# Two-hop graph aggregation, layer normalisation and top-two mixture-of-experts feed-forward

A Trainium2 kernel in raw Bass, and a series of changes to it. Each change is traced through the code, then its result is given.

The kernel normalises 6250 rows of 256 values, runs two hops of weighted neighbour sums over 62 chunks of 26 edge tiles, then routes every row to two of 16 experts and combines their outputs into `out`. In a hop GpSimd gathers source rows into the 26 slots of `rows`, the vector engine builds selection matrices in `sel`, the tensor engine sums them into `win[b]`, and Activation stores each window to `h_rows`. Token tiles of 104 rows, 61 in all with 10 rows in the last, are mostly interleaved with the second hop, and 113 expert steps of 128 slots follow. A separate slow path handles the edges tile by tile when `slow_i` is set. Each engine runs its own stream, and semaphores with cumulative thresholds order them, most buffers being doubled by the index b.

## The inputs

The reference program's inputs, by name, type and shape:

~~~text
x: float32 [6250, 256]
src: int32 [206250]
dst: int32 [206250]
edge_weight: float32 [206250]
L0_gnn_W: float32 [2, 256, 256]
L0_gnn_bias: float32 [256]
L0_ffn_gate_w: float32 [256, 16]
L0_ffn_gate_b: float32 [16]
L0_ffn_w1: float32 [16, 256, 512]
L0_ffn_b1: float32 [16, 512]
L0_ffn_w2: float32 [16, 512, 256]
L0_ffn_b2: float32 [16, 256]
L0_ffn_gamma: float32 [256]
L0_ffn_beta: float32 [256]
~~~

## The kernel

This version passes the check below. Parts that the changes do not touch are left out, as marked.

~~~python
from contextlib import ExitStack
import concourse.bass as bass
from concourse import mybir
ALU = mybir.AluOpType
ACT = mybir.ActivationFunctionType
AX_X = mybir.AxisListType.X
F32 = mybir.dt.float32
I32 = mybir.dt.int32
U32 = mybir.dt.uint32
P = 128
N = 6250
D = 256
DH = D // P
NE = 206250
EPS = 1e-5
CT = 26
CH = 62
CE = CT * P
NEP = CH * CE
SR = CT // 2
NR = N + P + 22
assert NEP >= NE and CH % 2 == 0
LR = 6
LG = 8
LMAIN = P * LR * LG
LTAIL = N - LMAIN
assert 0 < LTAIL <= P
TR = 104
TT = -(-N // TR)
TLAST = N - (TT - 1) * TR
LAG = 4
assert TT % 2 == 1 and CH - LAG == TT - 3
X = 16
F = 512
FH = F // P
CAP = NR
STEPS = (2 * N + X * (P - 1)) // P
SPARE = STEPS - (-(-2 * N // P))
NSLOT = X * CAP + SPARE * P
assert STEPS <= P and STEPS % 2 == 1
ROUND = 8388608.0
FAR = 1000.0
OUT = 65536.0
ETILES = NEP // P
def wait(eng, sem, value):
    if isinstance(value, int) and value <= 0:
        return
    eng.wait_ge(sem, value)
def wait_apart(eng, always, sem, value):
    if not isinstance(value, int):
        value = eng.to_reg(value)
    eng.wait_ge(always, 1)
    wait(eng, sem, value)
def build(nc, x, src, dst, edge_weight, gnn_w, gnn_bias, gate_w, gate_b, w1, b1, w2, b2, gamma, beta, out):
    ctx = ExitStack()
    with ctx:
        def sb(name, shape, dt=F32):
            return ctx.enter_context(nc.sbuf_tensor(name, shape, dt))
        def bank(name):
            return ctx.enter_context(nc.psum_tensor(name, [P, 512], F32))
        def sem(name):
            return ctx.enter_context(nc.semaphore(name))
        def sems(name, n):
            return [sem(f"{name}{i}") for i in range(n)]
        def dram(name, shape, dt=F32):
            return nc.dram_tensor(name, shape, dt).ap()
        xn_rows = dram("xn_rows", (N, D))
        h_rows = [dram("h1_rows", (NR, D)), dram("h2_rows", (NR, D))]
        t_rows = dram("t_rows", (N, D))
        res_rows = dram("res_rows", (N, D))
# ... lines 71 to 83 left out
        PK = NEP // P
# ... lines 85 to 87 left out
        pad_i = sb("pad_i", [1, 3 * P], I32)
        rows = sb("rows", [P, CT, D])
        sel = sb("sel", [P, SR, P])
        kept = sb("kept", [P, 2, D])
        shift = sb("shift", [P, 2, P])
# ... lines 93 to 163 left out
        def part(n):
            taken[0] += n
            return room[:, taken[0] - n:taken[0]]
# ... lines 167 to 247 left out
        tok_t = sem("tok_t")
        tok_out = sems("tok_out", 2)
        t_turned = sem("t_turned")
        t_turned_kept = sem("t_turned_kept")
# ... lines 252 to 254 left out
        tok_ranked = sem("tok_ranked")
        tok_placed = sem("tok_placed")
        tok_scattered = sems("tok_scattered", 2)
        counted = sem("counted")
# ... lines 259 to 274 left out
        y_out = sems("y_out", 2)
        pos_staged = sem("pos_staged")
        y_in = sems("y_in", 2)
        fin_in = sems("fin_in", 2)
        fin_var = sem("fin_var")
        fin_sd = sem("fin_sd")
        fin_scale = sem("fin_scale")
        fin_norm = sem("fin_norm")
        fin_ready = sem("fin_ready")
        out_stored = sems("out_stored", 2)
        block = ctx.enter_context(nc.Block())
        x_main = x[0:LMAIN, :].rearrange("(p r) d -> p r d", p=P)
        xn_main = xn_rows[0:LMAIN, :].rearrange("(p r) d -> p r d", p=P)
        hop_in = [xn_rows, h_rows[0][0:N, :]]
        gate_w_v = gate_w.rearrange("(k p) e -> p k e", p=P)
        gnn_w_v = gnn_w.rearrange("h (k p) d -> p (h k) d", p=P)
        def chunk_view(a, c):
            return a[bass.ds(c * CE, CE)].rearrange("(p j) -> p j", p=P)
        def as_row(a):
            return a.rearrange("(a n) -> a n", a=1)
        def tile_rows(i, r):
            return bass.ds(i * TR, r)
        @block.sync
        def _(sp):
            def load_ln(g, b, m):
                wait(sp, ln_applied, g - 1)
                sp.dma_start(ln_in[b], x_main[:, bass.ds(g * LR, LR), :]).then_inc(ln_loaded[b], 16)
# ... lines 302 to 321 left out
            def load_tokens(i, b, m, r):
                wait(sp, tok_res, i - 1)
                sp.dma_start(x_t[0:r, b, :], x[tile_rows(i, r), :]).then_inc(tok_in[b], 16)
                sp.dma_start(h_t[0:r, b, 0:D], h_rows[0][tile_rows(i, r), :]).then_inc(tok_in[b], 16)
                sp.dma_start(h_t[0:r, b, D:2 * D], h_rows[1][tile_rows(i, r), :]).then_inc(tok_in[b], 16)
            def load_edges(hop, c, b):
                wait(sp, tile_summed, CT * (c + CH * hop - 1))
                sp.dma_start(src_t[b][:], chunk_view(src_pad, c)).then_inc(edges_in[b], 16)
                sp.dma_start(dst_t[b][:], chunk_view(dst_pad, c)).then_inc(edges_in[b], 16)
                sp.dma_start(w_t[b][:], chunk_view(w_pad, c)).then_inc(edges_in[b], 16)
            def load_both(c, b, i, m):
                load_edges(1, c, b)
                wait_apart(sp, consts_ready, window_out, 16 * (CH + c))
                load_tokens(i, b, m, TR)
            sp.wait_ge(slow_known, 1)
            slow = sp.value_load(slow_i[0:1, 0:1], min_val=0, max_val=1)
            with sp.If(slow):
                for hop in range(2):
                    with sp.Fori(0, ETILES) as k:
                        e0 = k * P
                        sp.dma_start(s_src[:], src_pad[bass.ds(e0, P)].rearrange("(p a) -> p a", a=1)).then_inc(slow_loaded[hop][0], 16)
                        sp.dma_start(s_dst[:], dst_pad[bass.ds(e0, P)].rearrange("(p a) -> p a", a=1)).then_inc(slow_loaded[hop][1], 16)
                        sp.dma_start(s_w[:], w_pad[bass.ds(e0, P)].rearrange("(p a) -> p a", a=1)).then_inc(slow_loaded[hop][2], 16)
                        sp.dma_start(s_dst_row, as_row(dst_pad[bass.ds(e0, P)]).partition_broadcast(P)).then_inc(slow_loaded[hop][3], 16)
                        wait_apart(sp, consts_ready, slow_stored[hop], 16 * k + 16)
                load_tokens(0, 0, 0, TR)
                load_tokens(1, 1, 0, TR)
                with sp.Fori(1, TT // 2) as m:
                    load_tokens(2 * m, 0, m, TR)
                    load_tokens(2 * m + 1, 1, m, TR)
            with sp.Else():
                load_edges(0, 0, 0)
                load_edges(0, 1, 1)
                with sp.Fori(1, CH // 2) as q:
                    load_edges(0, 2 * q, 0)
                    load_edges(0, 2 * q + 1, 1)
                with sp.Fori(0, LAG // 2) as q:
# ... lines 359 to 362 left out
                with sp.Fori(LAG // 2 + 1, CH // 2) as q:
                    load_both(2 * q, 0, 2 * q - LAG, q - LAG // 2)
                    load_both(2 * q + 1, 1, 2 * q + 1 - LAG, q - LAG // 2)
                sp.wait_ge(window_out, 16 * 2 * CH)
                load_tokens(TT - 3, 0, TT // 2 - 1, TR)
                load_tokens(TT - 2, 1, TT // 2 - 1, TR)
# ... lines 369 to 383 left out
            def load_slots(s, b):
                at = sp.value_load(step_row[0:1, bass.ds(2 * s, 1)], min_val=0, max_val=NSLOT - P)
                e = sp.value_load(step_row[0:1, bass.ds(2 * s + 1, 1)], min_val=0, max_val=X - 1)
                wait(sp, xs_turned, s - 1)
                sp.dma_start(xs[b], slot_in[bass.ds(at, P), :]).then_inc(slots_in[b], 16)
                wait(sp, up_kept, s - 1)
                sp.dma_start(b1_t[b], b1[bass.ds(e, 1), :].partition_broadcast(P)).then_inc(slots_in[b], 16)
                wait(sp, y_kept, s - 1)
                sp.dma_start(b2_t[b], b2[bass.ds(e, 1), :].partition_broadcast(P)).then_inc(slots_in[b], 16)
            load_slots(0, 0)
            load_slots(1, 1)
            with sp.Fori(1, STEPS // 2) as m:
                load_slots(2 * m, 0)
                load_slots(2 * m + 1, 1)
            load_slots(STEPS - 1, 0)
            for b in range(2):
                sp.wait_ge(y_out[b], 16 * (STEPS // 2 + 1 - b))
                sp.wait_ge(tok_out[b], 32 * (TT // 2 + 1 - b))
            def load_final(i, b, r):
                wait(sp, fin_ready, i - 1)
                sp.dma_start(f_t[b][0:r, :], t_rows[tile_rows(i, r), :]).then_inc(fin_in[b], 16)
                sp.dma_start(f_res[b][0:r, :], res_rows[tile_rows(i, r), :]).then_inc(fin_in[b], 16)
            load_final(0, 0, TR)
            load_final(1, 1, TR)
            with sp.Fori(1, TT // 2) as m:
                load_final(2 * m, 0, TR)
                load_final(2 * m + 1, 1, TR)
            load_final(TT - 1, 0, TLAST)
            for b in range(2):
                sp.wait_ge(out_stored[b], 16 * (TT // 2 + 1 - b))
        @block.gpsimd
        def _(pool):
            exact = True
            pool.iota(col_id[:], [[1, P]], base=0, channel_multiplier=0, allow_small_or_imprecise_dtypes=exact).then_inc(iotas, 1)
            pool.iota(diff_id[:], [[-1, P]], base=0, channel_multiplier=1, allow_small_or_imprecise_dtypes=exact).then_inc(iotas, 1)
            pool.iota(row_id[:], [[0, 1]], base=0, channel_multiplier=1, allow_small_or_imprecise_dtypes=exact).then_inc(iotas, 1)
            pool.iota(need[:], [[TR, 64]], base=-TR * (LAG - 1), channel_multiplier=0, allow_small_or_imprecise_dtypes=exact).then_inc(iotas, 1)
            pool.iota(slot_base[:], [[CAP, X]], base=0, channel_multiplier=0, allow_small_or_imprecise_dtypes=exact).then_inc(iotas, 1)
            def scatter(i, b, m, r):
                wait_apart(pool, consts_ready, tok_placed, i + 1)
                for k in range(2):
                    pool.indirect_dma_start(slot_in[:, :], bass.IndirectOffsetOnAxis(ap=pos_t[b][0:r, k:k + 1], axis=0),
                                            t_t[0:r, b, :], None).then_inc(tok_scattered[b], 16)
            def gather_chunk(hop, c, b, q, scatters=None):
                wait_apart(pool, consts_ready, edges_in[b], 48 * (q + CH // 2 * hop) + 48)
                for j in range(CT):
                    if j % SR == 0:
                        wait_apart(pool, consts_ready, tile_summed, CT * (c + CH * hop) + j - SR)
                    pool.indirect_dma_start(rows[:, j, :], None, hop_in[hop][:, :],
                                            bass.IndirectOffsetOnAxis(ap=src_t[b][:, j:j + 1], axis=0)).then_inc(rows_in[j], 16)
                    if j == SR - 1 and scatters:
                        scatters()
            pool.wait_ge(slow_known, 1)
            for b in range(2):
                pool.wait_ge(ln_stored[b], 16 * (LG // 2))
            pool.wait_ge(tail_stored, 16)
            slow = pool.value_load(slow_i[0:1, 0:1], min_val=0, max_val=1)
            with pool.If(slow):
                pool.wait_ge(slow_zeroed, 16 * 2 * (NR // P))
                for hop in range(2):
                    with pool.Fori(0, ETILES) as k:
                        wait_apart(pool, consts_ready, slow_loaded[hop][0], 16 * k + 16)
                        pool.indirect_dma_start(s_rows, None, hop_in[hop][:, :],
                                                bass.IndirectOffsetOnAxis(ap=s_src[:, 0:1], axis=0)).then_inc(slow_rows[hop][0], 16)
                        wait_apart(pool, consts_ready, slow_loaded[hop][1], 16 * k + 16)
                        pool.indirect_dma_start(s_old, None, h_rows[hop][0:N, :],
                                                bass.IndirectOffsetOnAxis(ap=s_dst[:, 0:1], axis=0)).then_inc(slow_rows[hop][1], 16)
                        wait_apart(pool, consts_ready, slow_new, k + 1 + ETILES * hop)
                        pool.indirect_dma_start(h_rows[hop][0:N, :], bass.IndirectOffsetOnAxis(ap=s_put[:, 0:1], axis=0),
                                                s_new, None, bounds_check=N - 1, oob_is_err=False).then_inc(slow_stored[hop], 16)
                        wait_apart(pool, consts_ready, slow_stored[hop], 16 * k + 16)
                        pool.engine_nop()
                scatter(0, 0, 0, TR)
                scatter(1, 1, 0, TR)
                with pool.Fori(1, TT // 2) as m:
                    scatter(2 * m, 0, m, TR)
                    scatter(2 * m + 1, 1, m, TR)
            with pool.Else():
                gather_chunk(0, 0, 0, 0)
                gather_chunk(0, 1, 1, 0)
                with pool.Fori(1, CH // 2) as q:
                    gather_chunk(0, 2 * q, 0, q)
                    gather_chunk(0, 2 * q + 1, 1, q)
                pool.wait_ge(window_out, 16 * CH)
                with pool.Fori(0, LAG // 2) as q:
                    gather_chunk(1, 2 * q, 0, q)
                    gather_chunk(1, 2 * q + 1, 1, q)
                q0 = LAG // 2
                gather_chunk(1, LAG, 0, q0)
                gather_chunk(1, LAG + 1, 1, q0, lambda: scatter(0, 0, 0, TR))
                with pool.Fori(q0 + 1, CH // 2) as q:
                    gather_chunk(1, 2 * q, 0, q, lambda: scatter(2 * q - LAG - 1, 1, q - q0 - 1, TR))
                    gather_chunk(1, 2 * q + 1, 1, q, lambda: scatter(2 * q - LAG, 0, q - q0, TR))
                scatter(TT - 4, 1, TT // 2 - 2, TR)
                scatter(TT - 3, 0, TT // 2 - 1, TR)
                scatter(TT - 2, 1, TT // 2 - 1, TR)
            scatter(TT - 1, 0, TT // 2, TLAST)
            for b in range(2):
                pool.wait_ge(y_out[b], 16 * (STEPS // 2 + 1 - b))
            def gather_final(i, b, r):
                wait_apart(pool, consts_ready, fin_ready, i - 1)
                wait_apart(pool, consts_ready, pos_staged, i + 1)
                for k, y in ((0, y_a), (1, y_b)):
                    pool.indirect_dma_start(y[b][0:r, :], None, slot_out[:, :],
                                            bass.IndirectOffsetOnAxis(ap=pos_t[b][0:r, k:k + 1], axis=0)).then_inc(y_in[b], 16)
            gather_final(0, 0, TR)
            gather_final(1, 1, TR)
            with pool.Fori(1, TT // 2) as m:
                gather_final(2 * m, 0, TR)
                gather_final(2 * m + 1, 1, TR)
            gather_final(TT - 1, 0, TLAST)
        @block.scalar
        def _(act):
            for dest, view in ((gnn_w_sb[:], gnn_w_v), (gate_w_sb[:], gate_w_v),
# ... lines 498 to 502 left out
            def ln_apply(source, target, r, n, k0):
                for k in range(n):
                    last = act.activation(target[0:r, k, :] if n > 1 else target[0:r, :], source[0:r, k, :] if n > 1 else source[0:r, :],
                                          ACT.Identity, scale=ln_small[0:r, 4, k0 + k:k0 + k + 1], bias=ln_small[0:r, 5, k0 + k:k0 + k + 1])
                last.then_inc(ln_applied, 1)
            def ln_step(g, b, m):
                act.wait_ge(ln_var, g + 1)
                act.activation(ln_small[:, 1, 0:LR], ln_small[:, 0, 0:LR], ACT.Sqrt).then_inc(ln_sd, 1)
                wait(act, ln_stored[b], 16 * m)
                act.wait_ge(ln_scaled, g + 1)
                ln_apply(ln_in[b], ln_out[b], P, LR, 0)
                act.wait_ge(ln_applied, g + 1)
                act.dma_start(xn_main[:, bass.ds(g * LR, LR), :], ln_out[b]).then_inc(ln_stored[b], 16)
# ... lines 516 to 524 left out
            act.wait_ge(ln_applied, LG + 1)
            act.dma_start(xn_rows[LMAIN:N, :], tail_out[0:LTAIL, :]).then_inc(tail_stored, 16)
            act.wait_ge(base_spread, 1)
            act.copy(base[:, :], small[:, 0:64]).then_inc(base_kept, 1)
            act.wait_ge(slow_known, 1)
            for b in range(2):
                act.wait_ge(ln_stored[b], 16 * (LG // 2))
# ... lines 532 to 535 left out
            def tok_keep_turned(i, b, m, r):
                act.wait_ge(tok_turned, i + 1)
                wait(act, tok_projected, i)
                act.copy(hT_t[:, :, 0:r], turn[:, :].rearrange("p (k t) -> p k t", t=P)[:, :, 0:r]).then_inc(tok_turned_kept, 1)
            def tok_root(i, b, m, r):
                act.wait_ge(tok_var, i + 1)
                act.activation(tok_small[0:r, 1, 0:1], tok_small[0:r, 0, 0:1], ACT.Sqrt).then_inc(tok_sd, 1)
            def tok_store(i, b, m, r):
                act.wait_ge(tok_t, i + 1)
                act.dma_start(res_rows[tile_rows(i, r), :], res_t[0:r, b, :]).then_inc(tok_out[b], 16)
                act.dma_start(t_rows[tile_rows(i, r), :], t_t[0:r, b, :]).then_inc(tok_out[b], 16)
                act.wait_ge(t_turned, i + 1)
                wait(act, tok_gated, i)
                act.copy(tT_t[:, :, 0:r], turn2[:, 0:DH * P].rearrange("p (k t) -> p k t", t=P)[:, :, 0:r]).then_inc(t_turned_kept, 1)
            def tok_weigh(i, b, m, r):
                act.wait_ge(tok_chosen, i + 1)
                act.activation(gap_e[0:r, :], gap[0:r, :], ACT.Exp).then_inc(tok_exp, 1)
            def tokens(i, b, m, r):
                for step in (tok_keep_turned, tok_root, tok_store, tok_weigh):
                    step(i, b, m, r)
            def keep_window(hop, c, b):
                n = c + CH * hop
                act.wait_ge(window_summed, n + 1)
                wait(act, window_out, 16 * (n - 1))
                act.copy(kept[:, b, :], win[b][:, 0:D]).then_inc(window_kept, 1)
                at = act.value_load(base_row[0:1, bass.ds(c, 1)], min_val=0, max_val=N - 1)
                wait(act, window_out, 16 * n)
                act.wait_ge(window_kept, n + 1)
                act.dma_start(h_rows[hop][bass.ds(at, P), :], kept[:, b, :]).then_inc(window_out, 16)
            slow = act.value_load(slow_i[0:1, 0:1], min_val=0, max_val=1)
            with act.If(slow):
# ... lines 567 to 595 left out
            def keep_xs(s, b):
                act.wait_ge(xs_turned, s + 1)
                wait(act, up_done, s - 1)
                act.copy(xsT[b], turn2[:, 0:DH * P].rearrange("p (k t) -> p k t", t=P)).then_inc(xs_kept, 1)
            def keep_h(s, b):
                act.wait_ge(h_turned, s + 1)
                wait(act, down_done, s - 1)
                act.activation(hT[b], turn[:, :].rearrange("p (k t) -> p k t", t=P), ACT.Relu).then_inc(h_kept, 1)
            def store_y(s, b):
                act.wait_ge(y_kept, s + 1)
                act.dma_start(slot_out[bass.ds(s * P, P), :], ys[b]).then_inc(y_out[b], 16)
            def expert_step(s, b, ahead=True):
                keep_h(s, b)
                if ahead:
                    keep_xs(s + 2, b)
                store_y(s, b)
# ... lines 612 to 622 left out
            def final_pair(m, r, n):
                act.wait_ge(fin_var, m + 1)
                act.activation(tok_small[0:r, 1, 0:n], tok_small[0:r, 0, 0:n], ACT.Sqrt).then_inc(fin_sd, 1)
                act.wait_ge(fin_scale, m + 1)
                for b in range(n):
                    last = act.activation(f_norm[b][0:r, :], f_sum[b][0:r, :], ACT.Identity,
                                          scale=tok_small[0:r, 4, b:b + 1], bias=tok_small[0:r, 5, b:b + 1])
                last.then_inc(fin_norm, 1)
                for b in range(n):
                    act.wait_ge(fin_ready, 2 * m + b + 1)
                    act.dma_start(out[tile_rows(2 * m + b, r), :], f_out[b][0:r, :]).then_inc(out_stored[b], 16)
            with act.Fori(0, TT // 2) as m:
# ... lines 635 to 637 left out
        def _(dve):
# ... lines 639 to 653 left out
            dve.drain()
            dve.memset(gap_d[:], 0.0).then_inc(consts_ready, 1)
            def scale_of(small_, mv, r, c0, c1):
                v, sd, a, t, s, z = (small_[0:r, k, c0:c1] for k in range(6))
# ... lines 658 to 668 left out
            def ln_step(source, r, n, k0, g):
                for k in range(n):
                    dve.bn_stats(ln_stats[0:r, k0 + k, :], source[0:r, k, :] if n > 1 else source[0:r, :])
                dve.drain()
                for k in range(n):
                    dve.bn_aggr(ln_mv[0:r, k0 + k, :], ln_stats[0:r, k0 + k, :])
                dve.drain()
                wait(dve, ln_applied, g)
                dve.tensor_scalar(ln_small[0:r, 0, k0:k0 + n], ln_mv[0:r, k0:k0 + n, 1], EPS, None, ALU.add).then_inc(ln_var, 1)
                dve.wait_ge(ln_sd, g + 1)
                scale_of(ln_small, ln_mv, r, k0, k0 + n).then_inc(ln_scaled, 1)
# ... lines 680 to 707 left out
            dve.wait_ge(bad_summed, 1)
            dve.tensor_scalar(slow_i[:], small[:, 64:65], 0.0, None, ALU.is_gt).then_inc(slow_known, 1)
            def tok_residual(i, b, m, r):
                dve.wait_ge(tok_in[b], 48 * m + 48)
                wait(dve, tok_out[b], 32 * m)
                dve.tensor_tensor(mid_t[0:r, :], x_t[0:r, b, :], bias_sb[0:r, :], ALU.add)
                dve.drain()
# ... lines 715 to 721 left out
                dve.drain()
                dve.tensor_scalar(tok_small[0:r, 0, 0:1], tok_mv[0:r, 0:1, 1], EPS, None, ALU.add).then_inc(tok_var, 1)
            def tok_norm(i, b, m, r):
                dve.wait_ge(tok_sd, i + 1)
                scale_of(tok_small, tok_mv, r, 0, 1)
                dve.drain()
                wait(dve, tok_scattered[b], 32 * m)
                dve.tensor_scalar(t_t[0:r, b, :], mid_t[0:r, :], tok_mv[0:r, 0, 0:1], tok_small[0:r, 4, 0:1],
                                  ALU.subtract, ALU.mult).then_inc(tok_t, 1)
            def tok_choose(i, b, m, r):
                dve.wait_ge(tok_gated, i + 1)
# ... lines 733 to 745 left out
            def tok_place(i, b, m, r):
                dve.wait_ge(tok_exp, i + 1)
                dve.tensor_scalar(gap_d[0:r, :], gap_e[0:r, :], 1.0, None, ALU.add)
                dve.drain()
                dve.reciprocal(gap_r[0:r, :], gap_d[0:r, :])
                dve.drain()
                dve.tensor_tensor(wts_all[0:r, bass.ds(2 * i + 1, 1)], gap_e[0:r, :], gap_r[0:r, :], ALU.mult)
                dve.tensor_copy(wts_all[0:r, bass.ds(2 * i, 1)], gap_r[0:r, :])
                dve.wait_ge(tok_ranked, i + 1)
                dve.tensor_tensor(place[0:r, :], small2[0:r, X:2 * X], slot_base[0:r, :], ALU.add)
                dve.tensor_tensor(routed[0:r, :], routed[0:r, :], both[0:r, :], ALU.add)
                dve.drain()
                for k in range(2):
                    dve.tensor_tensor(placed[0:r, k, :], chosen[0:r, k, :], place[0:r, :], ALU.mult)
                dve.drain()
                dve.tensor_reduce(pos_f[0:r, :], placed[0:r, :, :], AX_X, ALU.add)
                dve.drain()
                dve.tensor_copy(pos_all[0:r, bass.ds(2 * i, 2)], pos_f[0:r, :])
                dve.tensor_copy(exp_all[0:r, bass.ds(2 * i, 2)], top_f[0:r, :])
                dve.tensor_copy(pos_t[b][0:r, :], pos_f[0:r, :]).then_inc(tok_placed, 1)
            def tokens(i, b, m, r):
                for step in (tok_residual, tok_norm, tok_choose, tok_place):
                    step(i, b, m, r)
            def select_chunk(hop, c, b, q, steps=None):
                n = c + CH * hop
                dve.wait_ge(edges_in[b], 48 * (q + CH // 2 * hop) + 48)
                dve.tensor_scalar(dst_rel[b][:], dst_t[b][:], base[:, bass.ds(c, 1)], None, ALU.subtract)
                wait(dve, window_summed, n - 1)
                dve.tensor_scalar(shift[:, b, :], diff_id[:], delta[:, bass.ds(c, 1)], None, ALU.is_equal).then_inc(shift_built, 1)
                dve.drain()
                for j in range(CT):
                    wait(dve, tile_summed, CT * n + j - SR + 1)
                    dve.tensor_scalar(sel[:, j % SR, :], col_id[:], dst_rel[b][:, j:j + 1], w_t[b][:, j:j + 1],
                                      ALU.is_equal, ALU.mult).then_inc(sel_built, 1)
                    if steps and j in steps:
                        steps[j]()
            def with_tokens(i, b, m):
                return {j: (lambda f=f: f(i, b, m, TR)) for j, f in ((14, tok_residual), (16, tok_norm), (21, tok_choose), (25, tok_place))}
            dve.wait_ge(slow_known, 1)
            slow = dve.value_load(slow_i[0:1, 0:1], min_val=0, max_val=1)
            with dve.If(slow):
                for hop in range(2):
                    with dve.Fori(0, ETILES) as k:
                        for loaded in slow_loaded[hop][1:]:
                            dve.wait_ge(loaded, 16 * k + 16)
                        dve.tensor_copy(s_dstf[:], s_dst[:])
                        dve.tensor_copy(s_dst_rowf, s_dst_row)
                        dve.drain()
                        dve.tensor_scalar(s_same_w, s_dst_rowf, s_dstf[:], s_w[:], ALU.is_equal, ALU.mult)
                        dve.scalar_tensor_tensor(out=s_same_below, in0=s_dst_rowf, scalar=s_dstf[:, 0:1], in1=below[:],
                                                 op0=ALU.is_equal, op1=ALU.mult)
                        dve.drain()
                        dve.engine_nop().then_inc(slow_sel, 1)
                        dve.wait_ge(slow_rows[hop][1], 16 * k + 16)
                        dve.wait_ge(slow_summed, k + 1 + ETILES * hop)
                        dve.tensor_tensor(s_new, s_old, win[0][:, 0:D], ALU.add)
                        dve.tensor_scalar(s_repf[:], small[:, 0:1], 0.0, OUT, ALU.is_gt, ALU.mult)
                        dve.drain()
                        dve.tensor_tensor(s_rep[:], s_repf[:], s_dstf[:], ALU.add)
                        dve.drain()
                        dve.tensor_copy(s_put[:], s_rep[:]).then_inc(slow_new, 1)
                tokens(0, 0, 0, TR)
                tokens(1, 1, 0, TR)
# ... lines 809 to 832 left out
            def tiles_of(target, counts):
                dve.tensor_scalar(target, counts, 1.0 / P, (P - 1.0) / P - 0.498, ALU.mult, ALU.add)
                dve.drain()
                dve.tensor_scalar(target, target, ROUND, None, ALU.add)
                dve.drain()
                return dve.tensor_scalar(target, target, -ROUND, None, ALU.add)
            tiles_of(tiles_T[:, :], small[0:X, 0:P]).then_inc(tiles_ready, 1)
            dve.tensor_tensor(zero_f[:], small[:, P:P + X], slot_base[:], ALU.add)
            dve.drain()
            dve.tensor_copy(zero_at[:], zero_f[:])
            dve.wait_ge(cumulated, 1)
            dve.tensor_copy(tiles_C[:], small2[:, 0:2 * X])
            dve.drain()
            dve.tensor_scalar(step_cmp[:], tiles_C[:, 0:X], row_id[:], None, ALU.is_le)
            dve.drain()
            dve.tensor_tensor(step_cum[:], step_cmp[:], tiles_C[:, X:2 * X], ALU.mult)
            dve.tensor_reduce(step_f[:, 0:1], step_cmp[:], AX_X, ALU.add)
            dve.drain()
            dve.tensor_reduce(step_f[:, 1:2], step_cum[:], AX_X, ALU.add)
            dve.drain()
            dve.tensor_tensor(step_f[:, 2:3], row_id[:], step_f[:, 1:2], ALU.subtract)
            dve.tensor_scalar(step_f[:, 3:4], step_f[:, 0:1], float(CAP), None, ALU.mult)
            dve.drain()
            dve.scalar_tensor_tensor(out=step_f[:, 3:4], in0=step_f[:, 2:3], scalar=float(P), in1=step_f[:, 3:4], op0=ALU.mult, op1=ALU.add)
            dve.tensor_scalar(step_f[:, 0:1], step_f[:, 0:1], X - 1.0, None, ALU.min)
            dve.drain()
            dve.tensor_copy(step_i[:, 0:1], step_f[:, 3:4])
            dve.tensor_copy(step_i[:, 1:2], step_f[:, 0:1])
            dve.drain()
            dve.memset(gap_d[:], 0.0).then_inc(steps_ready, 1)
            dve.tensor_tensor(slot_fix[:], tiles_C[:, 0:X], tiles_C[:, X:2 * X], ALU.subtract)
            dve.drain()
            dve.tensor_scalar(slot_fix[:], slot_fix[:], float(P), None, ALU.mult)
            dve.drain()
            dve.tensor_tensor(slot_fix[:], slot_fix[:], slot_base[:], ALU.subtract)
            for e in range(X):
                dve.drain()
                dve.tensor_scalar(pos_fix[:], exp_all[:], float(e), slot_fix[:, e:e + 1], ALU.is_equal, ALU.mult)
                dve.drain()
                dve.tensor_tensor(pos_all[:], pos_all[:], pos_fix[:], ALU.add)
            def keep_up(s, b, m):
                dve.wait_ge(slots_in[b], 48 * m + 48)
                wait(dve, h_turned, s - 1)
                dve.wait_ge(up_done, s + 1)
                dve.tensor_tensor(hb[b], win[b][:, :], b1_t[b], ALU.add).then_inc(up_kept, 1)
            def keep_down(s, b, m):
                wait(dve, y_out[b], 16 * m)
                dve.wait_ge(down_done, s + 1)
                dve.tensor_tensor(ys[b], proj[b][:, 0:D], b2_t[b], ALU.add).then_inc(y_kept, 1)
            def expert_step(s, b, m):
                if not (isinstance(s, int) and s == STEPS - 1):
                    keep_up(s + 1, 1 - b, m + b)
                keep_down(s, b, m)
# ... lines 886 to 894 left out
            def stage_places(i, b):
                dve.tensor_copy(pos_t[b][:], pos_all[:, bass.ds(2 * i, 2)]).then_inc(pos_staged, 1)
            def final_pair(m, r, n, ahead):
                for b in range(n):
# ... lines 899 to 901 left out
                    dve.scalar_tensor_tensor(out=f_mix[b][0:r, :], in0=y_a[b][0:r, :], scalar=wts_all[0:r, bass.ds(2 * i, 1)],
                                             in1=f_t[b][0:r, :], op0=ALU.mult, op1=ALU.add)
                dve.drain()
                for b in range(n):
                    dve.scalar_tensor_tensor(out=f_sum[b][0:r, :], in0=y_b[b][0:r, :], scalar=wts_all[0:r, bass.ds(4 * m + 2 * b + 1, 1)],
                                             in1=f_mix[b][0:r, :], op0=ALU.mult, op1=ALU.add)
                dve.drain()
                for b in range(n):
# ... lines 910 to 913 left out
                dve.drain()
                dve.tensor_scalar(tok_small[0:r, 0, 0:n], tok_mv[0:r, 0:n, 1], EPS, None, ALU.add).then_inc(fin_var, 1)
                for b in range(ahead):
                    stage_places(2 * m + 2 + b, b)
# ... lines 918 to 923 left out
                for b in range(n):
                    wait(dve, out_stored[b], 16 * m)
                    dve.tensor_tensor(f_out[b][0:r, :], f_scaled[b][0:r, :], f_res[b][0:r, :], ALU.add).then_inc(fin_ready, 1)
            for b in range(2):
                dve.wait_ge(tok_scattered[b], 32 * (TT // 2 + 1 - b))
# ... lines 929 to 938 left out
        def _(pe):
            pe.wait_ge(consts_ready, 1)
            pe.wait_ge(base_ready, 1)
            pe.matmul(small[:, 0:64], ones[0:1, :], base_rowf[:, :], start=True, stop=True).then_inc(base_spread, 1)
# ... lines 943 to 945 left out
            def tok_turn(i, b, m, r):
                pe.wait_ge(tok_in[b], 48 * m + 48)
                wait(pe, tok_turned_kept, i)
                for k in range(2 * DH):
                    last = pe.transpose(turn[:, k * P:k * P + r], h_t[0:r, b, k * P:(k + 1) * P], ident[0:r, 0:r])
                last.then_inc(tok_turned, 1)
            def tok_project(i, b, m, r):
                wait(pe, tok_res, i)
                pe.wait_ge(tok_turned_kept, i + 1)
                for k in range(2 * DH):
                    last = pe.matmul(proj[0][0:r, 0:D], hT_t[:, k, 0:r], gnn_w_sb[:, k, :], start=(k == 0), stop=(k == 2 * DH - 1))
                last.then_inc(tok_projected, 1)
            def tok_turn_t(i, b, m, r):
                wait(pe, t_turned_kept, i)
                pe.wait_ge(tok_t, i + 1)
                for k in range(DH):
                    last = pe.transpose(turn2[:, k * P:k * P + r], t_t[0:r, b, k * P:(k + 1) * P], ident[0:r, 0:r])
                last.then_inc(t_turned, 1)
            def tok_gate(i, b, m, r):
                wait(pe, tok_placed, i)
                pe.wait_ge(t_turned_kept, i + 1)
                for k in range(DH):
                    last = pe.matmul(small2[0:r, 0:X], tT_t[:, k, 0:r], gate_w_sb[:, k, :], start=(k == 0), stop=(k == DH - 1))
                last.then_inc(tok_gated, 1)
            def tok_rank(i, b, m, r):
                pe.wait_ge(tok_chosen, i + 1)
                pe.matmul(small2[0:r, X:2 * X], below[0:r, 0:r], both[0:r, :], start=True, stop=False)
                pe.matmul(small2[0:r, X:2 * X], ones[:, 0:r], routed[:, :], start=False, stop=True).then_inc(tok_ranked, 1)
            steps_at = {8: tok_turn, 11: tok_project, 17: tok_turn_t, 20: tok_gate, 24: tok_rank}
            def tokens(i, b, m, r):
                for step in (tok_turn, tok_project, tok_turn_t, tok_gate, tok_rank):
                    step(i, b, m, r)
            def sum_chunk(hop, c, b, token_tile=None):
                n = c + CH * hop
                wait(pe, window_kept, n - 1)
                for j in range(CT):
                    pe.wait_ge(sel_built, CT * n + j + 1)
                    pe.wait_ge(rows_in[j], 16 * n + 16)
                    pe.matmul(win[b][:, 0:D], sel[:, j % SR, :], rows[:, j, :], start=(j == 0), stop=False).then_inc(tile_summed, 1)
                    if token_tile and j in steps_at:
                        steps_at[j](*token_tile)
                pe.wait_ge(shift_built, n + 1)
                wait(pe, window_kept, n)
                pe.matmul(win[b][:, 0:D], shift[:, b, :], kept[:, 1 - b, :], start=False, stop=True).then_inc(window_summed, 1)
            pe.wait_ge(slow_known, 1)
            slow = pe.value_load(slow_i[0:1, 0:1], min_val=0, max_val=1)
            with pe.If(slow):
                for hop in range(2):
                    with pe.Fori(0, ETILES) as k:
                        pe.wait_ge(slow_sel, k + 1 + ETILES * hop)
                        pe.wait_ge(slow_rows[hop][0], 16 * k + 16)
                        pe.matmul(win[0][:, 0:D], s_same_w, s_rows, start=True, stop=True)
# ... lines 998 to 1025 left out
            def turn_xs(s, b, m):
                pe.wait_ge(slots_in[b], 48 * m + 48)
                wait(pe, xs_kept, s)
                for k in range(DH):
                    last = pe.transpose(turn2[:, k * P:(k + 1) * P], xs[b][:, k * P:(k + 1) * P], ident[:])
                last.then_inc(xs_turned, 1)
            def expert_of(s):
                return pe.value_load(step_row[0:1, bass.ds(2 * s + 1, 1)], min_val=0, max_val=X - 1)
            def up(s, b):
                e = expert_of(s)
                wait(pe, up_kept, s - 1)
                pe.wait_ge(xs_kept, s + 1)
                for k in range(DH):
                    last = pe.matmul(win[b][:, :], xsT[b][:, k, :], w1_sb[:, bass.ds(e * DH + k, 1), :], start=(k == 0), stop=(k == DH - 1))
                last.then_inc(up_done, 1)
            def turn_h(s, b):
                wait(pe, h_kept, s)
                pe.wait_ge(up_kept, s + 1)
                for k in range(FH):
                    last = pe.transpose(turn[:, k * P:(k + 1) * P], hb[b][:, k * P:(k + 1) * P], ident[:])
                last.then_inc(h_turned, 1)
            def down(s, b):
                e = expert_of(s)
                wait(pe, y_kept, s - 1)
                pe.wait_ge(h_kept, s + 1)
                for k in range(FH):
                    last = pe.matmul(proj[b][:, 0:D], hT[b][:, k, :], w2_sb[:, bass.ds(e * FH + k, 1), :], start=(k == 0), stop=(k == FH - 1))
                last.then_inc(down_done, 1)
            def expert_step(s, b, m, ahead=2):
                turn_h(s, b)
                if ahead >= 1:
                    up(s + 1, 1 - b)
                down(s, b)
                if ahead >= 2:
                    turn_xs(s + 2, b, m + 1)
# ... lines 1061 to 1073 left out
_INS = ["x", "src", "dst", "edge_weight", "L0_gnn_W", "L0_gnn_bias", "L0_ffn_gate_w", "L0_ffn_gate_b", "L0_ffn_w1",
        "L0_ffn_b1", "L0_ffn_w2", "L0_ffn_b2", "L0_ffn_gamma", "L0_ffn_beta"]
def kernel(**inputs):
# ... lines 1077 to 1081 left out
    for name in _INS:
        a = np.ascontiguousarray(inputs[name])
        arrays[f"in_{name}"] = a
        args.append(nc.dram_tensor(f"in_{name}", a.shape, mybir.dt.from_np(a.dtype), kind="ExternalInput").ap())
    args.append(nc.dram_tensor("out", (N, D), F32, kind="ExternalOutput").ap())
# ... lines 1087 to 1090 left out
~~~

## The check

Each version is built for the chip and then run in the instruction-level simulator with its race detector on. The run must end, and the outputs must be finite and agree with the reference within bounds. A version can fail by a data race (a PSUM bank conflict among them), a semaphore race, a deadlock, NaN or inf, wrong values, a read of memory that it has not written, or a refusal by the build. The simulator fills memory that was never written with NaN and refuses most reads of bytes that still belong to an earlier tile.

## Change 1, to the kernel above

~~~diff
--- before.py
+++ after.py
@@ -47,8 +47,6 @@
         return
     eng.wait_ge(sem, value)
 def wait_apart(eng, always, sem, value):
-    if not isinstance(value, int):
-        value = eng.to_reg(value)
     eng.wait_ge(always, 1)
     wait(eng, sem, value)
 def build(nc, x, src, dst, edge_weight, gnn_w, gnn_bias, gate_w, gate_b, w1, b1, w2, b2, gamma, beta, out):
@@ -482,7 +480,7 @@
                 pool.wait_ge(y_out[b], 16 * (STEPS // 2 + 1 - b))
             def gather_final(i, b, r):
                 wait_apart(pool, consts_ready, fin_ready, i - 1)
-                wait_apart(pool, consts_ready, pos_staged, i + 1)
+                pool.wait_ge(pos_staged, i + 1)
                 for k, y in ((0, y_a), (1, y_b)):
                     pool.indirect_dma_start(y[b][0:r, :], None, slot_out[:, :],
                                             bass.IndirectOffsetOnAxis(ap=pos_t[b][0:r, k:k + 1], axis=0)).then_inc(y_in[b], 16)
~~~

The change removes the `eng.to_reg(value)` step from `wait_apart` and makes the second wait in `gather_final` a plain `pool.wait_ge(pos_staged, i + 1)`. Two things are to be checked: whether each loop-dependent threshold in `wait_apart` still reaches its wait with the right value, and whether the wait directly before the indirect DMAs in `gather_final` holds them until `stage_places` has written `pos_t`.

`wait_apart` now runs `eng.wait_ge(always, 1)` and then `wait(eng, sem, value)`, which returns for an int of 0 or less and otherwise calls `eng.wait_ge(sem, value)`. Inside a `Fori` the value is an expression in the loop index. `wait_ge` takes such expressions elsewhere, as in `dve.wait_ge(edges_in[b], 48 * (q + CH // 2 * hop) + 48)`. With q = 1, `gather_chunk(0, 2 * q, 0, q)` waits for `edges_in[0]` at 96 and, at j = 0, for `tile_summed` at 26 * 2 - 13 = 39. Only ints are ever skipped, such as `fin_ready` at -1 and 0 for the first two tiles. Every threshold reaches its wait.

`stage_places` copies into `pos_t[b]`, and that copy itself carries `.then_inc(pos_staged, 1)`, one count per tile. `gather_final` for tile i waits for i + 1 directly before its two indirect DMAs. The `consts_ready` wait that disappears there is made by the `wait_apart` one line above, on the same queue. The DMAs of tile i are issued after its positions are written.

Verdict: it passes the check.

Result: the version passed the check.

## Change 2, to the kernel above

~~~diff
--- before.py
+++ after.py
@@ -398,7 +398,6 @@
             load_slots(STEPS - 1, 0)
             for b in range(2):
                 sp.wait_ge(y_out[b], 16 * (STEPS // 2 + 1 - b))
-                sp.wait_ge(tok_out[b], 32 * (TT // 2 + 1 - b))
             def load_final(i, b, r):
                 wait(sp, fin_ready, i - 1)
                 sp.dma_start(f_t[b][0:r, :], t_rows[tile_rows(i, r), :]).then_inc(fin_in[b], 16)
@@ -420,7 +419,8 @@
             pool.iota(need[:], [[TR, 64]], base=-TR * (LAG - 1), channel_multiplier=0, allow_small_or_imprecise_dtypes=exact).then_inc(iotas, 1)
             pool.iota(slot_base[:], [[CAP, X]], base=0, channel_multiplier=0, allow_small_or_imprecise_dtypes=exact).then_inc(iotas, 1)
             def scatter(i, b, m, r):
-                wait_apart(pool, consts_ready, tok_placed, i + 1)
+                pool.wait_ge(tok_placed, i + 1)
+                pool.wait_ge(consts_ready, 1)
                 for k in range(2):
                     pool.indirect_dma_start(slot_in[:, :], bass.IndirectOffsetOnAxis(ap=pos_t[b][0:r, k:k + 1], axis=0),
                                             t_t[0:r, b, :], None).then_inc(tok_scattered[b], 16)
~~~

The change removes the sync engine's `tok_out` waits before `load_final` and, in `scatter`, replaces `wait_apart` with a wait on `tok_placed` followed by one on `consts_ready`. Two things are to be checked: whether `scatter` reads `pos_t` only after `tok_place` has written it, and whether every store to `t_rows` and `res_rows` has landed before `load_final` reads those rows.

`tok_place` ends tile i with `dve.tensor_copy(pos_t[b][0:r, :], pos_f[0:r, :]).then_inc(tok_placed, 1)`, one count per tile. `scatter` waits for `tok_placed` at i + 1 and then for `consts_ready` at 1, and both stand before the indirect DMAs. `pos_t` is written by then.

`tok_store` issues two DMAs per tile from Activation, to `res_rows` and `t_rows`, each adding 16 to `tok_out[b]`. TT is 61, so 31 even tiles take `tok_out[0]` to 992 and 30 odd tiles take `tok_out[1]` to 960. The printed wait that remains is `wait(dve, tok_out[b], 32 * m)` in `tok_residual`, where m ends at 30 for b = 0 and at 29 for b = 1: thresholds 960 and 928.

The last 32 counts of each semaphore have no waiter. The `y_out` waits before `load_final` count the expert stores, and the Trainium skill's page on DMA names a transfer's own completion semaphore as the order an author has. The increments of the stores of tiles 59 and 60 are not ordered before the program's end: a semaphore race.

Verdict: it fails with a semaphore race.

Result: the version failed with a semaphore race.

~~~text
SemaphoreRace: The program ends on core 0 but no engine of the core is ordered after these semaphore increments. Wait for each on core 0 before the program ends (a plain Pool drain also waits for Pool's own DMAs):
  semaphore $187 tok_out0: Activation (I-2413) (incremented it to 976), Activation (I-2414) (incremented it to 992)
  semaphore $188 tok_out1: Activation (I-2399) (incremented it to 944), Activation (I-2400) (incremented it to 960)
~~~

## Change 3, to the kernel above

~~~diff
--- before.py
+++ after.py
@@ -343,7 +343,7 @@
                         sp.dma_start(s_dst[:], dst_pad[bass.ds(e0, P)].rearrange("(p a) -> p a", a=1)).then_inc(slow_loaded[hop][1], 16)
                         sp.dma_start(s_w[:], w_pad[bass.ds(e0, P)].rearrange("(p a) -> p a", a=1)).then_inc(slow_loaded[hop][2], 16)
                         sp.dma_start(s_dst_row, as_row(dst_pad[bass.ds(e0, P)]).partition_broadcast(P)).then_inc(slow_loaded[hop][3], 16)
-                        wait_apart(sp, consts_ready, slow_stored[hop], 16 * k + 16)
+                        sp.wait_ge(slow_stored[hop], 16 * k + 16)
                 load_tokens(0, 0, 0, TR)
                 load_tokens(1, 1, 0, TR)
                 with sp.Fori(1, TT // 2) as m:
@@ -398,7 +398,6 @@
             load_slots(STEPS - 1, 0)
             for b in range(2):
                 sp.wait_ge(y_out[b], 16 * (STEPS // 2 + 1 - b))
-                sp.wait_ge(tok_out[b], 32 * (TT // 2 + 1 - b))
             def load_final(i, b, r):
                 wait(sp, fin_ready, i - 1)
                 sp.dma_start(f_t[b][0:r, :], t_rows[tile_rows(i, r), :]).then_inc(fin_in[b], 16)
@@ -442,16 +441,20 @@
                 pool.wait_ge(slow_zeroed, 16 * 2 * (NR // P))
                 for hop in range(2):
                     with pool.Fori(0, ETILES) as k:
-                        wait_apart(pool, consts_ready, slow_loaded[hop][0], 16 * k + 16)
+                        pool.wait_ge(slow_loaded[hop][0], 16 * k + 16)
+                        pool.wait_ge(consts_ready, 1)
                         pool.indirect_dma_start(s_rows, None, hop_in[hop][:, :],
                                                 bass.IndirectOffsetOnAxis(ap=s_src[:, 0:1], axis=0)).then_inc(slow_rows[hop][0], 16)
-                        wait_apart(pool, consts_ready, slow_loaded[hop][1], 16 * k + 16)
-                        pool.indirect_dma_start(s_old, None, h_rows[hop][0:N, :],
+                        pool.wait_ge(slow_loaded[hop][1], 16 * k + 16)
+                        pool.wait_ge(consts_ready, 1)
+                        pool.indirect_dma_start(s_old, None, h_rows[hop][:, :],
                                                 bass.IndirectOffsetOnAxis(ap=s_dst[:, 0:1], axis=0)).then_inc(slow_rows[hop][1], 16)
-                        wait_apart(pool, consts_ready, slow_new, k + 1 + ETILES * hop)
-                        pool.indirect_dma_start(h_rows[hop][0:N, :], bass.IndirectOffsetOnAxis(ap=s_put[:, 0:1], axis=0),
-                                                s_new, None, bounds_check=N - 1, oob_is_err=False).then_inc(slow_stored[hop], 16)
-                        wait_apart(pool, consts_ready, slow_stored[hop], 16 * k + 16)
+                        pool.wait_ge(slow_new, k + 1 + ETILES * hop)
+                        pool.wait_ge(consts_ready, 1)
+                        pool.indirect_dma_start(h_rows[hop][:, :], bass.IndirectOffsetOnAxis(ap=s_put[:, 0:1], axis=0),
+                                                s_new, None, bounds_check=NR - 1, oob_is_err=False).then_inc(slow_stored[hop], 16)
+                        pool.wait_ge(slow_stored[hop], 16 * k + 16)
+                        pool.wait_ge(consts_ready, 1)
                         pool.engine_nop()
                 scatter(0, 0, 0, TR)
                 scatter(1, 1, 0, TR)
@@ -481,8 +484,9 @@
             for b in range(2):
                 pool.wait_ge(y_out[b], 16 * (STEPS // 2 + 1 - b))
             def gather_final(i, b, r):
-                wait_apart(pool, consts_ready, fin_ready, i - 1)
-                wait_apart(pool, consts_ready, pos_staged, i + 1)
+                wait(pool, fin_ready, i - 1)
+                pool.wait_ge(pos_staged, i + 1)
+                pool.wait_ge(consts_ready, 1)
                 for k, y in ((0, y_a), (1, y_b)):
                     pool.indirect_dma_start(y[b][0:r, :], None, slot_out[:, :],
                                             bass.IndirectOffsetOnAxis(ap=pos_t[b][0:r, k:k + 1], axis=0)).then_inc(y_in[b], 16)
~~~

The change drops the `tok_out` waits before `load_final`, widens the slow path's `h_rows` accesses to `NR` rows, and unpacks `wait_apart` there and in `gather_final`. Two things are to be checked: whether all stores to `t_rows` and `res_rows` have landed before `load_final` reads them, and whether `bounds_check=NR - 1` still drops every `s_put` entry offset by `OUT`.

Every call of `tok_store` starts one DMA into `res_rows` and one into `t_rows`, both with `.then_inc(tok_out[b], 16)`. Tiles 0, 2, ..., 60 use b = 0 and add 31 * 32 = 992. Tiles 1, 3, ..., 59 use b = 1 and add 30 * 32 = 960. With the sync engine's waits gone, `tok_residual` still has `wait(dve, tok_out[b], 32 * m)`. Its largest m is 30 on b = 0 and 29 on b = 1, so it covers counts up to 960 and 928. The two stores of tile 60 and the two of tile 59 raise the semaphores past every such threshold. `load_final` now follows waits on `y_out`, which count the DMAs of `store_y`.

`s_repf` is either 0 or `OUT`, 65536, and `s_put` is its sum with the destination row. NR is 6250 + 128 + 22 = 6400, so an offset entry exceeds the bound 6399 and is dropped, while node rows below 6250 land. The unpacked waits keep their thresholds.

The slow path holds, but the final `tok_out` increments have no engine ordered after them when the program ends.

Verdict: it fails with a semaphore race.

Result: the version failed with a semaphore race.

~~~text
SemaphoreRace: The program ends on core 0 but no engine of the core is ordered after these semaphore increments. Wait for each on core 0 before the program ends (a plain Pool drain also waits for Pool's own DMAs):
  semaphore $187 tok_out0: Activation (I-2406) (incremented it to 976), Activation (I-2407) (incremented it to 992)
  semaphore $188 tok_out1: Activation (I-2392) (incremented it to 944), Activation (I-2393) (incremented it to 960)
~~~

## Change 4, to the kernel above

~~~diff
--- before.py
+++ after.py
@@ -420,15 +420,17 @@
             pool.iota(need[:], [[TR, 64]], base=-TR * (LAG - 1), channel_multiplier=0, allow_small_or_imprecise_dtypes=exact).then_inc(iotas, 1)
             pool.iota(slot_base[:], [[CAP, X]], base=0, channel_multiplier=0, allow_small_or_imprecise_dtypes=exact).then_inc(iotas, 1)
             def scatter(i, b, m, r):
-                wait_apart(pool, consts_ready, tok_placed, i + 1)
+                pool.wait_ge(tok_placed, i + 1)
+                pool.wait_ge(consts_ready, 1)
                 for k in range(2):
                     pool.indirect_dma_start(slot_in[:, :], bass.IndirectOffsetOnAxis(ap=pos_t[b][0:r, k:k + 1], axis=0),
                                             t_t[0:r, b, :], None).then_inc(tok_scattered[b], 16)
             def gather_chunk(hop, c, b, q, scatters=None):
-                wait_apart(pool, consts_ready, edges_in[b], 48 * (q + CH // 2 * hop) + 48)
+                pool.wait_ge(edges_in[b], 48 * (q + CH // 2 * hop) + 48)
                 for j in range(CT):
                     if j % SR == 0:
-                        wait_apart(pool, consts_ready, tile_summed, CT * (c + CH * hop) + j - SR)
+                        wait(pool, tile_summed, CT * (c + CH * hop) + j - SR)
+                        pool.wait_ge(consts_ready, 1)
                     pool.indirect_dma_start(rows[:, j, :], None, hop_in[hop][:, :],
                                             bass.IndirectOffsetOnAxis(ap=src_t[b][:, j:j + 1], axis=0)).then_inc(rows_in[j], 16)
                     if j == SR - 1 and scatters:
~~~

The change replaces `wait_apart` in `scatter` and `gather_chunk` with direct waits, placing the `consts_ready` wait after the `tok_placed` and `tile_summed` waits. Two things are to be checked: whether the `edges_in` and `tile_summed` waits still hold each gather until `src_t` is loaded and its `rows` slot is free, and whether `scatter` still starts only after `tok_place` has written `pos_t`.

Chunk n = c + 62 * hop loads `src_t[b]`, `dst_t[b]` and `w_t[b]` with 16 counts each, so `edges_in[b]` gains 48 per chunk, and each hop has 31 chunks per buffer. The threshold `48 * (q + CH // 2 * hop) + 48` is the total including chunk n. `rows` has 26 slots, and the matmul that reads a slot increments `tile_summed`. Before j = 0 the wait is for 26n - 13, which means that the previous chunk's tiles 0 to 12 are consumed. Before j = 13 it is for 26n, which frees slots 13 to 25. For chunk 0 the values are -13 and 0, and `wait` skips them with nothing yet in the slots.

The `consts_ready` wait now comes after these, yet both must pass on one queue before the gather. GpSimd already passed `pool.wait_ge(slow_known, 1)`, whose increment follows that of `consts_ready` on the vector engine.

In `scatter`, tile i needs `tok_placed` at i + 1, and the copy into `pos_t[b]` in `tok_place` supplies that count. Its DMAs are issued after the write.

Verdict: it passes the check.

Result: the version passed the check.

## Change 5, to the kernel above

~~~diff
--- before.py
+++ after.py
@@ -285,7 +285,7 @@
         block = ctx.enter_context(nc.Block())
         x_main = x[0:LMAIN, :].rearrange("(p r) d -> p r d", p=P)
         xn_main = xn_rows[0:LMAIN, :].rearrange("(p r) d -> p r d", p=P)
-        hop_in = [xn_rows, h_rows[0][0:N, :]]
+        hop_in = [xn_rows, h_rows[0]]
         gate_w_v = gate_w.rearrange("(k p) e -> p k e", p=P)
         gnn_w_v = gnn_w.rearrange("h (k p) d -> p (h k) d", p=P)
         def chunk_view(a, c):
@@ -331,7 +331,8 @@
                 sp.dma_start(w_t[b][:], chunk_view(w_pad, c)).then_inc(edges_in[b], 16)
             def load_both(c, b, i, m):
                 load_edges(1, c, b)
-                wait_apart(sp, consts_ready, window_out, 16 * (CH + c))
+                sp.wait_ge(window_out, 16 * (CH + c))
+                sp.wait_ge(consts_ready, 1)
                 load_tokens(i, b, m, TR)
             sp.wait_ge(slow_known, 1)
             slow = sp.value_load(slow_i[0:1, 0:1], min_val=0, max_val=1)
@@ -343,7 +344,7 @@
                         sp.dma_start(s_dst[:], dst_pad[bass.ds(e0, P)].rearrange("(p a) -> p a", a=1)).then_inc(slow_loaded[hop][1], 16)
                         sp.dma_start(s_w[:], w_pad[bass.ds(e0, P)].rearrange("(p a) -> p a", a=1)).then_inc(slow_loaded[hop][2], 16)
                         sp.dma_start(s_dst_row, as_row(dst_pad[bass.ds(e0, P)]).partition_broadcast(P)).then_inc(slow_loaded[hop][3], 16)
-                        wait_apart(sp, consts_ready, slow_stored[hop], 16 * k + 16)
+                        sp.wait_ge(slow_stored[hop], 16 * k + 16)
                 load_tokens(0, 0, 0, TR)
                 load_tokens(1, 1, 0, TR)
                 with sp.Fori(1, TT // 2) as m:
~~~

The change makes `hop_in[1]` all of `h_rows[0]` and replaces `wait_apart` with direct waits in `load_both` and the sync engine's slow loop. Two things are to be checked: whether the second-hop gathers read only rows of `h_rows[0]` that have been written, and whether `load_both` starts `load_tokens` only after `window_out` shows that the `h_rows` rows it reads are stored.

The slice `h_rows[0][0:N, :]` starts at row 0 with a pitch of 256 values, and so does `h_rows[0]`, so an index names the same row in both. The indices come from `src_t`, loaded from `src_pad` in both hops, and hop 0 uses them on `xn_rows`, which has exactly N = 6250 rows. They therefore stay below 6250. GpSimd runs `pool.wait_ge(window_out, 16 * CH)`, which is 992, before the first gather of the second hop, and 62 first-hop window stores of 16 make that count. The gathers find their rows stored.

In `load_both` the waits for `window_out` at `16 * (CH + c)` and for `consts_ready` both precede `load_tokens` on the sync queue. `keep_window` waits for `window_out` at 16 * n before it issues store n, so at most one store is in flight and the count means that 62 first-hop and c second-hop windows have landed.

In the slow loop `sp.wait_ge(slow_stored[hop], 16 * k + 16)` still holds the next reload of `s_src`, `s_dst` and `s_w` until tile k's store is complete.

Verdict: it passes the check.

Result: the version passed the check.

## Change 6, on top of change 1

~~~diff
--- before.py
+++ after.py
@@ -396,7 +396,6 @@
             load_slots(STEPS - 1, 0)
             for b in range(2):
                 sp.wait_ge(y_out[b], 16 * (STEPS // 2 + 1 - b))
-                sp.wait_ge(tok_out[b], 32 * (TT // 2 + 1 - b))
             def load_final(i, b, r):
                 wait(sp, fin_ready, i - 1)
                 sp.dma_start(f_t[b][0:r, :], t_rows[tile_rows(i, r), :]).then_inc(fin_in[b], 16)
~~~

The change removes the sync engine's waits on `tok_out` that stood between the last `load_slots` and the first `load_final`. Two things are to be checked: whether another wait orders every `tok_store` write of `t_rows` and `res_rows` before the `load_final` that reads it, and whether `f_t` and `f_res` share no bytes that a `tok_store` DMA may still be reading.

The writers of `t_rows` and `res_rows` are the two DMAs in `tok_store`, each adding 16 to `tok_out[b]`, so a tile adds 32. There are 61 tiles: 31 with b = 0, which total 992, and 30 with b = 1, which total 960. The printed wait left on these semaphores is the vector engine's `wait(dve, tok_out[b], 32 * m)` in `tok_residual`. Tile i = 2m + b asks only for the tiles before it in its buffer, so it reaches 960 for tile 60 and 928 for tile 59. The stores of those two tiles have no successor in their buffer to wait for them. In front of `load_final` stand waits on `y_out`, which `store_y` increments for different DMAs, and no wait on `tok_out`.

The second place does not rest on these counts: the `tok_store` DMAs read `t_t` and `res_t`, tensors of their own, while `f_t` and `f_res` are parts of `rows`.

No wait covers the last 32 counts of either semaphore, so they are ordered before nothing up to the program's end, and the semaphores race.

Verdict: it fails with a semaphore race.

Result: the version failed with a semaphore race.

~~~text
SemaphoreRace: The program ends on core 0 but no engine of the core is ordered after these semaphore increments. Wait for each on core 0 before the program ends (a plain Pool drain also waits for Pool's own DMAs):
  semaphore $187 tok_out0: Activation (I-2408) (incremented it to 976), Activation (I-2409) (incremented it to 992)
  semaphore $188 tok_out1: Activation (I-2394) (incremented it to 944), Activation (I-2395) (incremented it to 960)
~~~

## Change 7, to the kernel above

~~~diff
--- before.py
+++ after.py
@@ -442,16 +442,20 @@
                 pool.wait_ge(slow_zeroed, 16 * 2 * (NR // P))
                 for hop in range(2):
                     with pool.Fori(0, ETILES) as k:
-                        wait_apart(pool, consts_ready, slow_loaded[hop][0], 16 * k + 16)
+                        pool.wait_ge(slow_loaded[hop][0], 16 * k + 16)
+                        pool.wait_ge(consts_ready, 1)
                         pool.indirect_dma_start(s_rows, None, hop_in[hop][:, :],
                                                 bass.IndirectOffsetOnAxis(ap=s_src[:, 0:1], axis=0)).then_inc(slow_rows[hop][0], 16)
-                        wait_apart(pool, consts_ready, slow_loaded[hop][1], 16 * k + 16)
-                        pool.indirect_dma_start(s_old, None, h_rows[hop][0:N, :],
+                        pool.wait_ge(slow_loaded[hop][1], 16 * k + 16)
+                        pool.wait_ge(consts_ready, 1)
+                        pool.indirect_dma_start(s_old, None, h_rows[hop][:, :],
                                                 bass.IndirectOffsetOnAxis(ap=s_dst[:, 0:1], axis=0)).then_inc(slow_rows[hop][1], 16)
-                        wait_apart(pool, consts_ready, slow_new, k + 1 + ETILES * hop)
-                        pool.indirect_dma_start(h_rows[hop][0:N, :], bass.IndirectOffsetOnAxis(ap=s_put[:, 0:1], axis=0),
-                                                s_new, None, bounds_check=N - 1, oob_is_err=False).then_inc(slow_stored[hop], 16)
-                        wait_apart(pool, consts_ready, slow_stored[hop], 16 * k + 16)
+                        pool.wait_ge(slow_new, k + 1 + ETILES * hop)
+                        pool.wait_ge(consts_ready, 1)
+                        pool.indirect_dma_start(h_rows[hop][:, :], bass.IndirectOffsetOnAxis(ap=s_put[:, 0:1], axis=0),
+                                                s_new, None, bounds_check=NR - 1, oob_is_err=False).then_inc(slow_stored[hop], 16)
+                        pool.wait_ge(slow_stored[hop], 16 * k + 16)
+                        pool.wait_ge(consts_ready, 1)
                         pool.engine_nop()
                 scatter(0, 0, 0, TR)
                 scatter(1, 1, 0, TR)
@@ -481,8 +485,9 @@
             for b in range(2):
                 pool.wait_ge(y_out[b], 16 * (STEPS // 2 + 1 - b))
             def gather_final(i, b, r):
-                wait_apart(pool, consts_ready, fin_ready, i - 1)
-                wait_apart(pool, consts_ready, pos_staged, i + 1)
+                wait(pool, fin_ready, i - 1)
+                pool.wait_ge(pos_staged, i + 1)
+                pool.wait_ge(consts_ready, 1)
                 for k, y in ((0, y_a), (1, y_b)):
                     pool.indirect_dma_start(y[b][0:r, :], None, slot_out[:, :],
                                             bass.IndirectOffsetOnAxis(ap=pos_t[b][0:r, k:k + 1], axis=0)).then_inc(y_in[b], 16)
~~~

The change widens the slow path's `h_rows` accesses to `NR` rows with `bounds_check=NR - 1`, and replaces `wait_apart` there and in `gather_final` with direct waits. Two things are to be checked: whether every `s_put` entry offset by `OUT` is still dropped while all others land in their rows, and whether `gather_final` still waits until `pos_t` is staged and its `y_a` and `y_b` buffers are free.

`s_repf` is the product of a comparison, 0 or 1, with `OUT`, 65536, and `s_put` is `s_repf` plus the destination row. NR is 6400, so an offset entry is at least 65536, beyond the bound 6399, and is dropped. A row below 6250 passes the bound, and it names the same place in `h_rows[hop][:, :]` as in its first N rows. The wait for `slow_zeroed` at 16 * 2 * 50 = 1600 precedes the loop. Trip k still waits for `slow_loaded` and `slow_stored` at 16k + 16 and for `slow_new` at k + 1 + 1612 * hop, each before the step it guards.

`gather_final` for tile i refills `y_a[b]` and `y_b[b]`, last used by tile i - 2. `fin_ready` gains one count per tile, on the `f_out` instruction that follows the reads of both buffers on the vector queue. The threshold i - 1 therefore means that tiles 0 to i - 2 are finished, and for i = 0 and 1 `wait` skips it. `pos_staged` at i + 1 comes from the copy into `pos_t[b]`. All three waits precede the DMAs.

Verdict: it passes the check.

Result: the version passed the check.

## Change 8, on top of change 7

~~~diff
--- before.py
+++ after.py
@@ -47,8 +47,6 @@
         return
     eng.wait_ge(sem, value)
 def wait_apart(eng, always, sem, value):
-    if not isinstance(value, int):
-        value = eng.to_reg(value)
     eng.wait_ge(always, 1)
     wait(eng, sem, value)
 def build(nc, x, src, dst, edge_weight, gnn_w, gnn_bias, gate_w, gate_b, w1, b1, w2, b2, gamma, beta, out):
@@ -420,15 +418,17 @@
             pool.iota(need[:], [[TR, 64]], base=-TR * (LAG - 1), channel_multiplier=0, allow_small_or_imprecise_dtypes=exact).then_inc(iotas, 1)
             pool.iota(slot_base[:], [[CAP, X]], base=0, channel_multiplier=0, allow_small_or_imprecise_dtypes=exact).then_inc(iotas, 1)
             def scatter(i, b, m, r):
-                wait_apart(pool, consts_ready, tok_placed, i + 1)
+                pool.wait_ge(tok_placed, i + 1)
+                pool.wait_ge(consts_ready, 1)
                 for k in range(2):
                     pool.indirect_dma_start(slot_in[:, :], bass.IndirectOffsetOnAxis(ap=pos_t[b][0:r, k:k + 1], axis=0),
                                             t_t[0:r, b, :], None).then_inc(tok_scattered[b], 16)
             def gather_chunk(hop, c, b, q, scatters=None):
-                wait_apart(pool, consts_ready, edges_in[b], 48 * (q + CH // 2 * hop) + 48)
+                pool.wait_ge(edges_in[b], 48 * (q + CH // 2 * hop) + 48)
                 for j in range(CT):
                     if j % SR == 0:
-                        wait_apart(pool, consts_ready, tile_summed, CT * (c + CH * hop) + j - SR)
+                        wait(pool, tile_summed, CT * (c + CH * hop) + j - SR)
+                        pool.wait_ge(consts_ready, 1)
                     pool.indirect_dma_start(rows[:, j, :], None, hop_in[hop][:, :],
                                             bass.IndirectOffsetOnAxis(ap=src_t[b][:, j:j + 1], axis=0)).then_inc(rows_in[j], 16)
                     if j == SR - 1 and scatters:
@@ -485,9 +485,8 @@
             for b in range(2):
                 pool.wait_ge(y_out[b], 16 * (STEPS // 2 + 1 - b))
             def gather_final(i, b, r):
-                wait(pool, fin_ready, i - 1)
+                wait_apart(pool, consts_ready, fin_ready, i - 1)
                 pool.wait_ge(pos_staged, i + 1)
-                pool.wait_ge(consts_ready, 1)
                 for k, y in ((0, y_a), (1, y_b)):
                     pool.indirect_dma_start(y[b][0:r, :], None, slot_out[:, :],
                                             bass.IndirectOffsetOnAxis(ap=pos_t[b][0:r, k:k + 1], axis=0)).then_inc(y_in[b], 16)
~~~

The change drops `eng.to_reg(value)` from `wait_apart`, uses direct waits in `scatter` and `gather_chunk`, and rearranges the waits in `gather_final`. Two things are to be checked: whether loop-dependent thresholds on `tok_placed`, `edges_in` and `tile_summed` still guard the buffers their DMAs use, and whether `gather_final`, with its `pos_staged` wait last, reads `pos_t` only after `stage_places` has written it.

In `scatter`, tile i waits for `tok_placed` at i + 1, and `tok_place` gives one count per tile on its copy into `pos_t[b]`. The loop over q from 3 to 30 passes i = 1 to 56 as expressions, which `wait_ge` takes as it does in `select_chunk`. In `gather_chunk`, `edges_in[b]` gains 48 per chunk, and the threshold is the total including this chunk. `tile_summed` is asked for 26n - 13 before slots 0 to 12 and for 26n before slots 13 to 25, exactly the matmuls that last read them. `wait` skips only ints of 0 or less, so it drops no loop expression, and the later `consts_ready` wait removes none of these conditions.

`gather_final` first waits for `consts_ready` and for `fin_ready` at i - 1, by which tile i - 2 has finished with the same `y_a[b]` and `y_b[b]`. It then waits for `pos_staged` at i + 1. `stage_places` attaches that count to `dve.tensor_copy(pos_t[b][:], pos_all[:, bass.ds(2 * i, 2)])`, so the indirect DMAs after it find tile i's positions in `pos_t[b]`.

Verdict: it passes the check.

Result: the version passed the check.
